# A change to a kernel

A Trainium2 kernel in raw Bass. Each change is traced through the code before it is run; then its result is given, and at the end why.

## The kernel

This version passes the check below. Parts that the changes do not touch are left out, as marked.

~~~python
import math
from contextlib import ExitStack
import numpy as np
import concourse.bass as bass
from concourse import mybir
F32 = mybir.dt.float32
BF16 = mybir.dt.bfloat16
I32 = mybir.dt.int32
F32R = mybir.dt.float32r
U32 = mybir.dt.uint32
ALU = mybir.AluOpType
ACT = mybir.ActivationFunctionType
AX = mybir.AxisListType.X
P = 128
B, S, D = 4, 1024, 256
# ... lines 16 to 18 left out
HALF = 512
# ... lines 20 to 97 left out
def load_group(sp, keep, dh, g):
    Q, K, PT, done = keep["Q"][g % 3], keep["K"][g % 3], keep["PT"], keep["qk_in"][g % 3]
    for buf, src, (one, two) in ((Q, PT[0], (0, dh)), (K, PT[1], (2 * dh, 0))):
# ... lines 101 to 106 left out
def project(nc, a, keep, sems, tag, ne, groups):
    ns = 64 // ne
    gb = groups // B
    w = D // gb
    X, ident, VA = keep["X"], keep["ident"], keep["VA"]
    PT, Q, K, parts, blank, out = (keep[k] for k in ("PT", "Q", "K", "parts", "qk_blank", "parts_out"))
    flat = keep["AO"][:].rearrange("p g t w -> p (g t w)")
    room = lambda k, n: flat[:, k:k + n]
    with ExitStack() as ctx:
# ... lines 116 to 139 left out
        with nc.Block() as block:
            @block.sync
            def _(sp):
# ... lines 143 to 146 left out
                for i in range(B // 2):
                    for u in range(N // 2):
# ... lines 149 to 151 left out
                        for p in range(2):
                            for h in range(2):
                                sp.dma_start(dst[p, bass.ds(2 * i + k, 1), c, h].rearrange("o s e t -> (o s) e t"),
                                             parts[u % 4][64 * h:64 * h + 64, p, :].bitcast(F32)).then_inc(out[u % 4], 16)
# ... lines 156 to 161 left out
            def _(pool):
                for k in range(3):
                    pool.memset(K[k][:].bitcast(F32), 1.0).then_inc(blank, 1)
# ... lines 165 to 169 left out
            def _(act):
# ... lines 171 to 176 left out
                def first(i, n):
# ... lines 178 to 180 left out
                    act.activation(parts[n // 2 % 4][:, 0, (n % 2) * HALF:(n % 2 + 1) * HALF],
# ... lines 182 to 197 left out
            def _(dve):
                dve.sem_inc(qk_read, 6)
                for k in range(3):
                    dve.memset(Q[k][:].bitcast(F32), 0.0).then_inc(blank, 1)
# ... lines 202 to 213 left out
                def subtract(i, n):
                    dve.wait_ge(hi, i * N + n + 1)
                    to, col = parts[n // 2 % 4], slice((n % 2) * HALF, (n % 2 + 1) * HALF)
# ... lines 217 to 258 left out
def attend(nc, a, keep, sems, tag, dh, groups, causal):
    gb = groups // B
# ... lines 261 to 263 left out
    VA, AO, ident, Q, K, ld, parts_out = (keep[k] for k in ("VA", "AO", "ident", "Q", "K", "qk_in", "parts_out"))
    RH = 64 if causal else 32
# ... lines 266 to 269 left out
    steps = [(q, t, max(0, t - 4 * q) * P if causal else 0) for q in range(2) for t in range(TB)
             if not causal or t < 4 * (q + 1)]
    diagonal = [causal and t >= 4 * q for q, t, _ in steps]
    ends = [max(n for n, st in enumerate(steps) if st[0] == q) for q in range(2)]
    pairs = []
    blocks = [(t, h) for t in range(TB) for h in range(2)]
    if causal:
        blocks = [(4, 0), (5, 0), (3, 0), (0, 0), (7, 1), (4, 1), (6, 0), (7, 0), (2, 0), (1, 0), (6, 1), (5, 1)]
    order = [(s, at) for s in (0, 2) for at in blocks] if causal else [(s, at) for at in blocks for s in (2, 0)]
    for s, (t, h) in order:
        keys = (t + 1) * P if causal else S
        n = min(HALF, keys - h * HALF)
        pairs.append((s, t, h, n, causal and h * HALF + n == keys))
    NS, NP2 = len(steps), len(pairs)
    LATE = 5
    BACK, HALVES = (2, 2) if causal else (1, 2)
    RING = BACK + 1
    assert NS * 4 % (4 * RING) == 0 and BACK < LATE
    assert NP2 == 2 * NS
# ... lines 289 to 291 left out
    with ExitStack() as ctx:
        m = Mem(nc, ctx)
        psM = [m.ps(f"{tag}_attn_psM{k}", 2 * HALF) for k in range(2)]
        psS = [m.ps(f"{tag}_attn_psS{k}", HALF) for k in range(4)]
        V = [m.sb(f"{tag}_attn_V{k}", [P, TB, vh, 32]) for k in range(3)]
        E = [keep["parts"][k // 4][:, k % 4 // 2, (k % 2) * HALF:(k % 2 + 1) * HALF].bitcast(F32) for k in range(4 * RING)]
        mask = m.sb(f"{tag}_attn_mask", [P, 2, P])
        if causal:
# ... lines 300 to 331 left out
        m_read = sems.sem(f"{tag}_attn_m_read")
# ... lines 333 to 337 left out
        def run(turn):
            for g in range(groups + 2):
                turn(At(g, None, 3), g < groups, 1 <= g <= groups, g >= 2)
        def cuts(g, n):
            return g.times(4 * sum(diagonal), 4 * sum(diagonal[:n]))
        def in_turn(new, last):
            return range(NS if new or last else LATE + BACK + 4)
        taken, left, s_at = [], [], {}
        for g in range(1, groups + 2):
            new, last, old = g < groups, g <= groups, g >= 2
            for n in in_turn(new, last):
                at = (g - 1, n - LATE) if n >= LATE else (g - 2, NS + n - LATE)
                summed = (g - 1, n - LATE - BACK) if n >= LATE + BACK else (g - 2, NS + n - LATE - BACK)
                live = 0 <= at[0] < groups
# ... lines 352 to 354 left out
                if 0 <= summed[0] < groups and (summed[1] == 0 or summed[1] - 1 in ends):
# ... lines 356 to 361 left out
                if 0 <= summed[0] < groups and summed[1] in ends:
# ... lines 363 to 381 left out
        def m_item(g, p):
            return g * NP2 + p, (g * NP2 + p) % 2
        with nc.Block() as block:
            @block.sync
            def _(sp):
                sp.dma_start(mask[:], a["causal"]).then_inc(maskin, 16)
                if shared == 2:
                    sp.dma_start(lam4[:], a[f"{tag}_lambda"].rearrange("(o k) d -> o k d", o=1).broadcast_to([P, 4, dh])).then_inc(lamin, 16)
                def turn(t, new, last, old):
                    if new and t.base >= 1:
# ... lines 392 to 397 left out
                    if last:
                        g = t + -1
                        sp.wait_ge(m_cut, g.times(2, 2))
                        for s in range(4):
                            c, r = head(s)
                            for j in range(2):
                                sp.dma_start(Q[g.slot][r + TOP + j:r + TOP + j + 1, c, :].bitcast(F32),
                                             mparts[g.slot][s * TB:(s + 1) * TB, j, :].bitcast(F32)).then_inc(mx[g.slot], 16)
                run(turn)
                for k in range(3):
                    n = len(range(k, groups, 3))
                    sp.wait_ge(mx[k], 128 * n)
            @block.gpsimd
            def _(pool):
# ... lines 412 to 450 left out
                def turn(t, new, last, old):
                    if new:
                        copy(t)
                    for n in in_turn(new, last):
# ... lines 455 to 464 left out
                pool.wait_ge(o_norm, 2 * groups)
            @block.scalar
            def _(act):
# ... lines 468 to 473 left out
                def exps(g, n):
                    q, kt, c0 = steps[n]
                    for s in range(4):
                        i, bank = s_item(g, n, s)
# ... lines 478 to 480 left out
                        act.activation(E[(4 * n + s) % (4 * RING)][:, c0:], psS[bank][:, c0:], ACT.Exp, scale=scale).then_inc(e_done, 1)
                def maxima(g):
                    i, bank = s_item("T", g)
# ... lines 484 to 487 left out
                    act.activation(mparts[k][:, 0, :], psS[bank][0:4 * TB, 0:P], ACT.Copy).then_inc(m_cut, 1)
                    act.activation(mT[k][:], psS[bank][0:4 * TB, 0:P], ACT.Copy).then_inc(e_done, 1)
                def back(g, q):
                    i, bank = s_item("B", g, q)
# ... lines 492 to 494 left out
                    act.activation(ob[q][:].rearrange("p t s c -> p (t s c)"), psS[bank][:], ACT.Copy).then_inc(e_done, 1)
                def evacuate(g, q):
                    act.wait_ge(o_done, NS * g + RING + ends[q] + 1)
                    act.activation(oT[q][:], psS[bank_of["O", g, q]][:], ACT.Copy).then_inc(e_done, 1)
                def turn(t, new, last, old):
                    for n in in_turn(new, last):
# ... lines 501 to 517 left out
            def _(dve):
                dve.memset(tops[:], LOWEST).then_inc(m_neg, 1)
                if causal:
# ... lines 521 to 539 left out
                def reduce(t, p):
                    s, qt, h, n, masked = pairs[p]
                    i, bank = m_item(t.base, p)
                    dve.wait_ge(m_done, i + 1)
                    if masked:
                        for j in range(2):
                            row = (s + j) * TB + qt
                            part = psM[bank][:, j * HALF:j * HALF + n]
                            last = dve.tensor_tensor_reduce(part, part, wide[:, HALF - n:], 1.0, LOWEST,
                                                            ALU.add, ALU.max, tops[:, row, h:h + 1])
                        last.then_inc(m_read, 1)
                        return
                    src = psM[bank][:].rearrange("p (s n) -> p s n", s=2)[:, :, 0:n]
                    dst = tops[:].rearrange("p (s t) h -> p s t h", s=4)[:, s:s + 2, qt, h]
                    dve.tensor_reduce(dst, src, AX, ALU.max).then_inc(m_read, 1)
                def combine(t):
                    dve.wait_ge(m_read, m_item(t.base, NP2 - 1)[0] + 1)
                    dve.tensor_reduce(negm[t.slot][:], tops[:], AX, ALU.max, negate=True).then_inc(m_neg, 1)
                def invert(g, q):
                    dve.wait_ge(e_done, freed["B", g, q])
                    if g >= 1:
                        dve.wait_ge(o_norm, 2 * (g - 1) + q + 1)
                    dve.reciprocal(rec[q][:], ob[q][:, :, :, DV]).then_inc(o_rec, 1)
                def turn(t, new, last, old):
                    if new:
                        dve.wait_ge(m_neg, t.times(1, 1))
                    for n in in_turn(new, last):
                        if new:
                            for p in (2 * n, 2 * n + 1):
                                reduce(t, p)
                        if shared == 2 and t.base == 0 and n == 2:
                            lambdas()
                        if shared == 2 and t.base == 0 and n == 6:
                            signs()
                        if old and n == 1:
                            invert(t.base - 2, 0)
                        if old and n == BACK1 + 2:
                            invert(t.base - 2, 1)
                    if new:
                        combine(t)
                run(turn)
            @block.tensor
            def _(pe):
                pe.sem_inc(o_done, RING)
                def score(g, n, s):
                    q, kt, c0 = steps[n]
                    c, r = head(s)
                    i, bank = s_item(g.base, n, s)
                    pe.wait_ge(e_done, order[g.base, n, s] + 1)
                    pe.matmul(psS[bank][:, c0:], K[g.slot][r:r + RH, c, kt * P:(kt + 1) * P],
                              Q[g.slot][r:r + RH, c, q * HALF + c0:(q + 1) * HALF], start=True, stop=True).then_inc(s_done, 1)
                def product(at, n, half):
                    g = At(at, None, 3)
                    q, kt, c0 = steps[n]
                    lo, hi = max(c0, half * HALF // HALVES), (half + 1) * HALF // HALVES
                    if lo >= hi:
                        return
                    if lo == c0:
                        if n == 0 or steps[n - 1][0] != q:
                            pe.wait_ge(e_done, order["O", at, q] + 1)
                        if n == 0:
                            pe.wait_ge(v_in, g.times(1, 1))
                        if diagonal[n]:
                            pe.wait_ge(e_cut, cuts(g, n + 1))
                        else:
                            pe.wait_ge(e_done, freed[at, n, 3])
                    for s in range(4):
                        last = pe.matmul(psS[bank_of["O", at, q]][32 * s:32 * s + 32, lo:hi], V[g.slot][:, kt, s // shared, :],
                                         E[(4 * n + s) % (4 * RING)][:, lo:hi], start=(kt == 0 and half == 0), stop=(n == ends[q]),
                                         skip_group_check=True)
                    if half == HALVES - 1:
                        last.then_inc(o_done, 1)
                def products(t, n, last, old, half):
                    j = n - LATE - BACK
                    if j >= 0 and last:
                        product(t.base - 1, j, half)
                    if j < 0 and old:
                        product(t.base - 2, NS + j, half)
                def turn_back(g, q):
                    i, bank = s_item("B", g, q)
                    pe.wait_ge(e_done, freed["O", g, q])
                    pe.wait_ge(e_done, order["B", g, q] + 1)
                    for j in range(4):
                        last = pe.transpose(psS[bank][:, j * P:(j + 1) * P], oT[q][:, j * P:(j + 1) * P], ident[:])
                    last.then_inc(s_done, 1)
                def most(t, p, j):
                    s, qt, h, n, _ = pairs[p]
                    i, bank = m_item(t.base, p)
                    if j == 1:
                        if i >= 2:
                            pe.wait_ge(m_read, i - 1)
                    c, r = head(s + j)
                    last = pe.matmul(psM[bank][:, j * HALF:j * HALF + n], Q[t.slot][r:r + TOP, c, qt * P:(qt + 1) * P],
# ... lines 633 to 638 stand in the diff
                    pe.wait_ge(e_done, order["T", g] + 1)
                    pe.transpose(psS[bank][0:4 * TB, 0:P], negm[g % 3][:], ident[:]).then_inc(s_done, 1)
                def turn(t, new, last, old):
                    if new:
                        pe.wait_ge(ld[t.slot], t.over(LD, LD))
                    for n in in_turn(new, last):
                        k = n - LATE
                        g, step = (t + -1, k) if k >= 0 else (t + -2, NS + k)
                        live = last if k >= 0 else old
                        if last and k == 0:
                            pe.wait_ge(mx[g.slot], g.over(128, 128))
                        for s in range(4):
                            if live:
# ... lines 652 to 657 stand in the diff
                            turn_maxima(t.base - 1)
                        if old and n == BACK1:
                            turn_back(t.base - 2, 1)
                        if last and n == BACK0:
                            turn_back(t.base - 1, 0)
                run(turn)
LAMBDA_INIT = 0.8 - 0.6 * math.exp(-0.3 * 12)
BLK = 4
def merge(nc, a, keep, sems, tag, groups, rms):
    gb = groups // B
    dense = groups == 1
    X, ident, AO = keep["X"], keep["ident"], keep["AO"]
    NB = NT // BLK
    SPAN = DC * BLK * P
    FIRST = 0 if dense else 2 if rms else 1
    LAG = FIRST + 2
    def block(t):
        b, q = divmod(t, TB // BLK)
        return AO[:, b * gb:(b + 1) * gb, q * BLK:(q + 1) * BLK, :]
    def turns(turn):
        for t in range(NB + LAG):
            turn(*(t - j if 0 <= t - j < NB else None for j in range(LAG + 1)))
    with ExitStack() as ctx:
        m = Mem(nc, ctx)
        sb = lambda name, shape, dt=F32: m.sb(f"{tag}_merge_{name}", shape, dt)
        two = lambda name, shape, dt=F32: [sb(f"{name}{k}", shape, dt) for k in range(2)]
        sem = lambda name: sems.sem(f"{tag}_merge_{name}")
        wo = sb("wo", [P, DC, D])
        eps = sb("eps", [P, 1])
        y, st, mv, sd, rs = two("y", [P, BLK, D]), two("st", [P, BLK, 6]), two("mv", [P, BLK, 2]), two("sd", [P, BLK]), two("rs", [P, BLK])
        psY = [m.ps(f"{tag}_merge_psY{k}", BLK * D) for k in range(2)]
        if not dense:
            hn = two("hn", [P, BLK, D])
            hT = two("hT", [P, BLK, DC, P])
            psT = [m.ps(f"{tag}_merge_psT{k}", SPAN) for k in range(2)]
        if rms:
            w = AO.shape[3]
            rw = sb("rw", [P, DV])
            sq, hm = (two(n, [P, gb, BLK, w]) for n in ("sq", "hm"))
            ss, sr, ri = (two(n, [P, BLK * H]) for n in ("ss", "sr", "ri"))
        loaded, const = sem("loaded"), sem("const")
        squared, rooted, meaned, scaled, weighed = sem("squared"), sem("rooted"), sem("meaned"), sem("scaled"), sem("weighed")
        turned, hT_in, y_done = sem("turned"), sem("hT_in"), sem("y_done")
        summed, deviated, normed, passed = sem("summed"), sem("deviated"), sem("normed"), sem("passed")
        heads = lambda x: x.rearrange("p g k (h d) -> p (g k h) d", d=DV)
        with nc.Block() as block_:
            @block_.sync
            def _(sp):
                sp.dma_start(wo[:], a[f"{tag}_wo"]).then_inc(loaded, 16)
                if rms:
                    sp.dma_start(rw[:], a["L1_attn_rms_weight"].rearrange("(o d) -> o d", o=1).broadcast_to([P, DV])).then_inc(loaded, 16)
            @block_.scalar
            def _(act):
                act.wait_ge(const, 1)
                def square(t):
                    if t >= 2:
                        act.wait_ge(meaned, t - 1)
                    act.activation(sq[t % 2][:], block(t), ACT.Square).then_inc(squared, 1)
                def root(t):
                    act.wait_ge(meaned, t + 1)
                    if t >= 2:
                        act.wait_ge(scaled, 2 * (t - 2) + 1)
                    act.activation(sr[t % 2][:], ss[t % 2][:], ACT.Sqrt, bias=eps[:], scale=1.0 / DV).then_inc(rooted, 1)
                def copy(t):
                    act.wait_ge(turned, t + 1)
                    if t >= 2:
                        act.wait_ge(y_done, t - 1)
                    act.activation(hT[t % 2][:].rearrange("p t c n -> p (t c n)"), psT[t % 2][:], ACT.Copy).then_inc(hT_in, 1)
                def deviation(t):
                    act.wait_ge(summed, 3 * t + 3)
                    if t >= 2:
                        act.wait_ge(normed, 2 * (t - 2) + 1)
                    act.activation(sd[t % 2][:], mv[t % 2][:, :, 1], ACT.Sqrt, bias=eps[:]).then_inc(deviated, 1)
                def turn(*at):
                    if rms and at[0] is not None:
                        square(at[0])
                    if not dense and at[FIRST] is not None:
                        copy(at[FIRST])
                    if rms and at[0] is not None:
                        root(at[0])
# ... lines 738 to 933 left out
def cross(nc, a, keep, sems):
# ... lines 935 to 941 left out
    with ExitStack() as ctx:
# ... lines 943 to 962 left out
        psS = [m.ps(f"x0_psS{k}", HALF) for k in range(2)]
# ... lines 964 to 980 left out
        with nc.Block() as block:
            @block.tensor
            def _(pe):
# ... lines 984 to 1013 left out
                def scores(u, pair):
# ... lines 1015 to 1017 left out
                    for hp in (2 * pair, 2 * pair + 1):
# ... lines 1019 to 1021 left out
                        pe.matmul(psS[hp % 2][:], KB[rows, c * B + u // PER, :, :].rearrange("p h k -> p (h k)"),
# ... lines 1023 to 1064 left out
            def _(act):
# ... lines 1066 to 1071 left out
                def exps(u, pair):
                    if pair % 2 == 0 and u >= 1:
                        act.wait_ge(o_made, 4 * (u - 1) + pair + 2)
                    for hp in (2 * pair, 2 * pair + 1):
                        act.wait_ge(s_done, 8 * u + hp + 1)
                        act.activation(E[:, hp, :], psS[hp % 2][:], ACT.Exp, scale=0.25).then_inc(e_done, 1)
# ... lines 1078 to 1263 left out
        chosen, before = two("chosen", [P, BLK, EX], BF16), two("before", [P, BLK, EX], BF16)
# ... lines 1265 to 1856 left out
def latent_attend(nc, a, keep, sems):
# ... lines 1858 to 1862 left out
    NS = len(STEPS)
    PAIRS = [(t, h) for t in range(TB) for h in range(2)] + [(None, None)]
    LATE = 5
    KEYS = S + P
# ... lines 1867 to 1893 left out
    with ExitStack() as ctx:
        m = Mem(nc, ctx)
        ring = lambda name, n, shape, dt=F32: [m.sb(f"x1_{name}{k}", shape, dt) for k in range(n)]
        Q, K = ring("Q", 3, [P, 2, S], F32R), ring("K", 3, [P, 2, KEYS], F32R)
# ... lines 1898 to 1907 left out
        psM = [m.ps(f"x1_psM{k}", 2 * HALF) for k in range(2)]
        psS = [m.ps(f"x1_psS{k}", HALF) for k in range(3)]
# ... lines 1910 to 1914 left out
        m_done, m_read, m_neg, m_cut = sem("m_done"), sem("m_read"), sem("m_neg"), sem("m_cut")
# ... lines 1916 to 1922 left out
        with nc.Block() as block:
            @block.sync
            def _(sp):
                def load(g):
# ... lines 1927 to 1931 left out
                    sp.dma_start(Q[k][:].bitcast(F32), QT.rearrange("j d n -> d j n")[rows, :, b * S:(b + 1) * S]).then_inc(ld[k], 16)
                    sp.dma_start(K[k][:, :, 0:S].bitcast(F32), KT.rearrange("j d n -> d j n")[rows, :, b * S:(b + 1) * S]).then_inc(ld[k], 16)
                    sp.dma_start(K[k][:, :, S:S + CTX].bitcast(F32), kTc[:, :, c, b, :].bitcast(F32)).then_inc(ld[k], 16)
# ... lines 1935 to 1952 left out
            def _(pool):
                for k in range(3):
                    pool.memset(K[k][:, :, S + CTX:].bitcast(F32), 0.0).then_inc(blank, 1)
# ... lines 1956 to 1991 left out
            def _(act):
                def exps(s):
# ... lines 1994 to 1999 left out
                    for h in range(2):
# ... lines 2001 to 2003 left out
                        act.activation(tile(s, h)[:], psS[i % 3][:], ACT.Exp, **bias).then_inc(e_done, 1)
                def maxima(g):
# ... lines 2006 to 2009 left out
                    act.activation(mT[g % 2][:], psS[i % 3][0:2 * TB, 0:P], ACT.Copy).then_inc(e_done, 1)
# ... lines 2011 to 2015 left out
                def totals(u):
# ... lines 2017 to 2020 left out
                    act.activation(zs[u % 2][:], psS[i % 3][:], ACT.Copy).then_inc(e_done, 1)
# ... lines 2022 to 2031 left out
            def _(dve):
                def reduce(g, p):
# ... lines 2034 to 2038 left out
                    src = psM[i % 2][:].rearrange("p (s n) -> p s n", s=2)
                    dst = tops[g % 2][:].rearrange("p (s t) h -> p s t h", s=2)
                    if t is None:
                        dve.tensor_reduce(dst[:, :, :, 2], src.rearrange("p s (t n) -> p s t n", t=TB), AX, ALU.max).then_inc(m_read, 1)
                    else:
                        dve.tensor_reduce(dst[:, :, t, h], src, AX, ALU.max).then_inc(m_read, 1)
                def combine(g):
                    if g >= 2:
                        dve.wait_ge(s_done, s_index["T", g - 2] + 1)
                    dve.wait_ge(m_read, m_index(g, len(PAIRS) - 1) + 1)
# ... lines 2049 to 2087 left out
            def _(pe):
# ... lines 2089 to 2093 left out
                def scores(s):
# ... lines 2095 to 2100 left out
                    banks = [psS[s_index["S", s, h] % 3] for h in range(2)]
                    for j, (x, y) in enumerate(PRODUCTS):
                        for h in range(2):
# ... lines 2104 to 2106 left out
                            pe.matmul(banks[h][:], K[k][rows, x, kt * P:(kt + 1) * P], Q[k][rows, y, cols],
                                      start=(j == 0), stop=False, skip_group_check=True)
                    for h in range(2):
                        rows = slice(LD * h, LD * h + LD)
                        pe.matmul(banks[h][:], ones[rows, :], top[g % 2][rows, cols], start=False, stop=True,
                                  skip_group_check=True).then_inc(s_done, 1)
                def maxima(g, p):
# ... lines 2114 to 2118 left out
                    if i >= 2:
                        pe.wait_ge(m_read, i - 1)
                    if t is None:
                        for h in range(2):
                            rows = slice(LD * h, LD * h + 1)
                            pe.matmul(psM[i % 2][:, h * HALF:(h + 1) * HALF], ones[rows, :],
                                      maskrow[rows, b * CTX:(b + 1) * CTX].unsqueeze(1).broadcast_to([1, TB, CTX]),
                                      start=True, stop=False, skip_group_check=True)
                        for qt in range(TB):
                            for j, (x, y) in enumerate(PRODUCTS):
                                for h in range(2):
                                    rows = slice(LD * h, LD * h + LD)
                                    last = pe.matmul(psM[i % 2][:, h * HALF + qt * CTX:h * HALF + (qt + 1) * CTX],
                                                     Q[k][rows, y, qt * P:(qt + 1) * P], K[k][rows, x, S:S + CTX],
                                                     start=False, stop=(j == 2), skip_group_check=True)
                        last.then_inc(m_done, 1)
                        return
                    for j, (x, y) in enumerate(PRODUCTS):
                        for h in range(2):
                            rows = slice(LD * h, LD * h + LD)
                            last = pe.matmul(psM[i % 2][:, h * HALF:(h + 1) * HALF], Q[k][rows, y, t * P:(t + 1) * P],
                                             K[k][rows, x, half * HALF:(half + 1) * HALF], start=(j == 0), stop=(j == 2),
                                             skip_group_check=True)
                    last.then_inc(m_done, 1)
                def turn_maxima(g):
# ... lines 2144 to 2146 left out
                    pe.transpose(psS[i % 3][0:2 * TB, 0:P], negm[g % 2][:], ident[:]).then_inc(s_done, 1)
                def product(s):
# ... lines 2149 to 2153 left out
                    for h in range(2):
                        v = VL[:, b * TB + kt, 2 * c + h, :] if kt < TB else Vc[:, b, 2 * c + h, :]
                        last = pe.matmul(psO[LD * h:LD * h + LD, :], v, tile(s, h)[:], start=(kt == 0), stop=(kt == TB),
                                         skip_group_check=True)
                    last.then_inc(o_done, 1)
                def totals(u):
                    i = s_index["Z", u]
                    free(i)
                    for h in range(2):
                        pe.wait_ge(sums[h], (u + 1) * NK)
                        last = pe.matmul(psS[i % 3][LD * h:LD * h + LD, :], onesz[:], acc[h][u % 2][:], start=True, stop=True,
                                         skip_group_check=True)
# ... lines 2166 to 2177 left out
HC = 4
# ... lines 2179 to 2182 left out
def choose(nc, a, keep, sems):
# ... lines 2184 to 2190 left out
    with ExitStack() as ctx:
# ... lines 2192 to 2234 left out
        with nc.Block() as block:
# ... lines 2236 to 2253 left out
            def _(pe):
# ... lines 2255 to 2296 left out
                for i in range(len(SHIFTS)):
                    pe.wait_ge(found, i + 1)
                    k = 0 if i < EXACT else 1
                    pe.matmul(psC[:, k:k + 1], same_row[:].rearrange("p r n -> p (r n)"), flag[:], start=(i in (0, EXACT)), stop=True,
                              skip_group_check=True).then_inc(summed, 1)
# ... lines 2302 to 2427 left out
def take(nc, a, keep, sems):
# ... lines 2429 to 2434 left out
    with ExitStack() as ctx:
# ... lines 2436 to 2441 left out
        psS = m.ps("f1t_psS", HC * HALF)
# ... lines 2443 to 2451 left out
        with nc.Block() as block:
            @block.tensor
            def _(pe):
                def spread(i):
                    b, h = i // 2, i % 2
                    pe.wait_ge(h_dve, 2 * i)
                    for c in range(HC):
                        last = pe.matmul(psS[:, c * HALF:(c + 1) * HALF], onehot[:, (b * HC + c) * P:(b * HC + c + 1) * P],
# ... lines 2460 to 2491 left out
            def _(dve):
                dve.memset(eps[:], LN_EPS).then_inc(const, 1)
                def masked(t):
# ... lines 2495 to 2498 left out
                    dve.tensor_tensor(hm[t % 2][:], HT[:, :, t * COLS:(t + 1) * COLS],
                                      psS[:].rearrange("p (c n) -> p c n", c=HC)[:, :, t % 2 * COLS:(t % 2 + 1) * COLS],
# ... lines 2501 to 2525 left out
def attention(nc, a, keep, sems, layer, dh, groups):
    with nc.cleanup_on_exit(), ExitStack() as own:
        w = 4 * DV * 16 // groups
        mem = Mem(nc, own)
        keep["VA"] = mem.sb(f"L{layer}_VA", [P, groups, TB, w])
        keep["AO"] = mem.sb(f"L{layer}_AO", [P, groups, TB, w])
        with ExitStack() as both:
            mem2 = Mem(nc, both)
            for name in ("Q", "K"):
                keep[name] = [mem2.sb(f"L{layer}_{name}{k}", [P, 2, S], F32R) for k in range(3)]
            keep["parts"] = [mem2.sb(f"L{layer}_parts{k}", [P, 2, S], F32R) for k in range(4)]
# ... lines 2537 to 2539 left out
            project(nc, a, keep, sems, f"L{layer}", dh // 2, groups)
            attend(nc, a, keep, sems, f"L{layer}", dh, groups, layer == 0)
        merge(nc, a, keep, sems, f"L{layer}", groups, layer == 1)
# ... lines 2543 to 2576 left out
def decoder(nc, a, stages=None):
    with ExitStack() as ctx:
        sems = Mem(nc, ctx)
        keep = {"X": sems.sb("X", [P, NT, D]), "ident": sems.sb("ident", [P, P]), "identb": sems.sb("identb", [P, P], BF16)}
        keep["PT"] = [nc.dram_tensor(f"parts_{n}", (2 * B * D, S), F32).ap() for n in "qk"]
# ... lines 2582 to 2586 left out
def layouts(x):
# ... lines 2588 to 2595 left out
    f["causal"] = np.ascontiguousarray(np.stack([upper, upper.T], 1)).astype(np.float32)
# ... lines 2597 to 2661 left out
~~~

## The check

Each version is built for the chip and then run in the instruction-level simulator with its race detector on. The run must end, and the outputs must be finite and agree with the reference within bounds. A version can fail by a data race, a semaphore race, a deadlock, NaN or inf, wrong values, a read of memory that it has not written, or a refusal by the build. The simulator fills memory that was never written with NaN and refuses most reads of bytes that still belong to an earlier tile.

## Change 1, to the kernel above

~~~diff
--- before.py
+++ after.py
@@ -633,6 +633,8 @@
                                      K[t.slot][r:r + TOP, c, h * HALF:h * HALF + n], start=True, stop=True)
                     if j == 0:
                         last.then_inc(m_done, 1)
+                def busy(bank):
+                    pe.matmul(bank, K[0][:, 0, 0:P], Q[0][:, 0, 0:HALF], start=True, stop=True, skip_group_check=True)
                 def turn_maxima(g):
                     i, bank = s_item("T", g)
                     pe.wait_ge(m_neg, g + 2)
@@ -652,6 +654,13 @@
                                 score(g, step, s)
                             if new:
                                 most(t, 2 * n + s // 2, 1 - s % 2)
+                            if new and not last and s % 2 == 1:
+                                for _ in range(pairs[2 * n + s // 2][3] // 256):
+                                    busy(psS[3][:])
+                            if causal and last and not new and s % 2 == 1:
+                                if n == 0 and s == 1:
+                                    pe.wait_ge(m_read, groups * NP2)
+                                busy(psM[0][:, 0:HALF])
                             if (s + 1) * HALVES % 4 == 0:
                                 products(t, n, last, old, (s + 1) * HALVES // 4 - 1)
                         if last and n == 0:
~~~

### Trace

1. Hunks in order.
 - Hunk 1 adds `busy(bank)`: a matmul reading `K[0][:, 0, 0:P]` and `Q[0][:, 0, 0:HALF]`, all 128 partitions, half c = 0, into a given PSUM bank, with no increment.
 - Hunk 2a: in a turn with `new and not last`, for s = 1 and 3, `busy(psS[3][:])` is issued n//256 times.
 - Hunk 2b: in a causal turn with `last and not new`, for s = 1 and 3, `busy(psM[0][:, 0:HALF])` is issued, once preceded by `pe.wait_ge(m_read, groups * NP2)`.

2. Operand legality. The stationary operand is 128 x 128 and the moving operand 128 x 512, both F32R in SBUF. The output is 512 fp32, one bank. `pool.memset(K[k][:]..., 1.0)` and `dve.memset(Q[k][:]..., 0.0)` in `project` give every row a value. Both names come from `keep`, so they are the same buffers. Nothing is unwritten here.

3. Hunk 2a runs only at base 0: `new` is g < groups and `last` is 1 <= g. There `live` is False for every n (`last` and `old` both False), so no `score` is issued. psS[3] has no consumer yet, and its next write comes from PE itself. The Trainium skill (PSUM) says matmuls start and complete in program order, so the later `start=True` write replaces the scratch. For pair lengths 128, 256, 384 and 512 the count is 0, 1, 1, 2, all legal.

4. Do the turn-0 reads of Q[0] race with a load? `pe.wait_ge(ld[t.slot], t.over(LD, LD))` with slot 0 precedes them. The sync writes of group 0's maxima rows wait for `m_cut` >= 2, which follows ACT's reading of the transpose in `turn_maxima(0)`. PE issues that transpose in turn 1, after every turn-0 busy, so those reads are finished. This closes.

5. Hunk 2b, the PSUM side. `m_read >= groups * NP2` means DVE has read every psM item, and no `most` follows, since `new` is False. psM[0] is free. Can the wait hang? `turn_maxima(groups - 1)` in the same n = 0 already needs `m_neg` from `combine`, which waits for the last `m_read`. DVE's inverts in turn groups - 1 depend on `turn_back` calls that PE issued by that turn. No cycle shows in the printed lines.

6. Hunk 2b, the SBUF side. In turn t = groups, which group sits in slot 0? The call's `groups` value is in left-out lines, but shapes fix it for the causal layer. `w = 4 * DV * 16 // groups` and, in `project`, `w = D // gb` = 1024 / groups, so DV = 16. RH = 64 gives 128 / 64 = 2 row bands times 2 halves = 4 heads a group. With 16 heads of width 16, that is 4 groups a batch and 16 groups. The last group is 15, and 15 % 3 = 0: slot 0 is the live group's slot.

7. Who writes Q[0] during that turn? Sync, with `last` True and g = 15, waits for `m_cut` >= 32, then issues `sp.dma_start(Q[g.slot][r + TOP + j:r + TOP + j + 1, c, :]...)` for s = 0..3, j = 0, 1. Four heads at 64 rows each need both values of c, so c = 0 is written, over all columns including 0:512.

8. Order against PE in turn 16:
 - n = 0: two busies, then `turn_maxima(15)`. These two precede the transpose and are safe.
 - ACT and GpSimd cut the maxima, `m_cut` reaches 32, and sync starts the eight DMAs.
 - n = 1, 2, 3, 4: eight more busies read Q[0] rows 0..127, including rows r + TOP + j.
 - n = 5: `if last and k == 0: pe.wait_ge(mx[g.slot], g.over(128, 128))`, the first wait on those DMAs.

 Does anything order the eight reads with the DMAs? The scores for n < 5 are group 14's, from slot 2, and wait on `e_done` only. `e_done` follows ACT, not the DMA. Nothing makes sync wait for these busies either. The reads and the writes overlap unordered.

9. From n = 5 onward the busies follow the `mx` wait and are read-only beside group 15's scores. The discarded result does not excuse the earlier reads: a race is judged by access, and psM[0] is never consumed, so values would stay right.

10. Forecast: the turn-0 filler closes. The last-turn filler at n = 1..4 reads Q[0] while the maxima rows of group 15 are written there by DMA. That lack of order holds on every schedule, so the race detector should report a data race. The one reservation is that groups = 16 is inferred from shapes.

Verdict before the run: it fails with a data race (chance of passing: 13 in 100).

### Result

The version failed with a data race.

~~~text
RaceCondition: Single-core race (core 0)
WRITE(L0_Q0) without proper synchronization with prior op READ(L0_Q0) which is PE instruction #3000, but this WRITE is only synchronized with PE instructions through #2990. The current op is SDMA packets on HWDGE queue of SP (qSPDynamicHW) engines 0,1,2,3,4,5,6,7 (#450 on engine 0).
Prior Instruction I-10376 :  PE Matmult out=[dt.float32@L0_attn_psM0_set:[[1024, 128], [1, 512]]] in=[dt.float32r@L0_Q0_set:[[2048, 128], [1, 512]], dt.float32r@L0_K0_set:[[2048, 128], [1, 128]]] start_tensor_calc=True stop_tensor_calc=True tile_size=(128, 128) tile_position=(0, 0) 
Current Instruction I-1306 :  SP DMACopy wait:S[L0_attn_m_cut]>=32 out=[dt.float32@L0_Q0_set+126976:[[2048, 1], [128, 8], [1, 128]]] in=[dt.float32@L0_attn_mparts0_set:[[256, 8], [1, 1], [1, 128]]] queue=qSPDynamicHW mode=Copy oob_is_err=True cce_op=AluOpType.bypass single_packet=False ant_dge_precooked=False  update:S[L0_attn_mx0]+=16
~~~

## Trying a fix

Step 8 found this: L0_Q0 is `Q[0]`, PE #3000 is a `busy` read, and the SP DMA waiting for L0_attn_m_cut>=32 is group 15's. Reading slot `t.slot` supplies idle operands: slot 1 in turn 16, where groups 15 and 14 hold 0 and 2; still slot 0 in turn 0.

~~~diff
--- before.py
+++ after.py
@@ -634,6 +634,6 @@
                     if j == 0:
                         last.then_inc(m_done, 1)
-                def busy(bank):
-                    pe.matmul(bank, K[0][:, 0, 0:P], Q[0][:, 0, 0:HALF], start=True, stop=True, skip_group_check=True)
+                def busy(t, bank):
+                    pe.matmul(bank, K[t.slot][:, 0, 0:P], Q[t.slot][:, 0, 0:HALF], start=True, stop=True, skip_group_check=True)
                 def turn_maxima(g):
                     i, bank = s_item("T", g)
@@ -657,9 +657,9 @@
                             if new and not last and s % 2 == 1:
                                 for _ in range(pairs[2 * n + s // 2][3] // 256):
-                                    busy(psS[3][:])
+                                    busy(t, psS[3][:])
                             if causal and last and not new and s % 2 == 1:
                                 if n == 0 and s == 1:
                                     pe.wait_ge(m_read, groups * NP2)
-                                busy(psM[0][:, 0:HALF])
+                                busy(t, psM[0][:, 0:HALF])
                             if (s + 1) * HALVES % 4 == 0:
                                 products(t, n, last, old, (s + 1) * HALVES // 4 - 1)
~~~

Slot 1 last held group 13, whose loads and maxima rows PE already awaited, and no group 16 exists to be loaded there. The last-turn reads then meet no DMA, while turn 0 keeps its operands. No wait, count or space changes. The remaining risk lies in left-out load lines and in layer 1, whose turn-0 filler may not have been reached before the reported race. Chance of passing: 90 in 100.

The patched version passed the check.

The run confirms that the last-turn fillers meet no write in slot 1 and that layer 1's turn-0 filler passes too; the patched version was not run on a chip. The patch cures the fault: it removes the shared operand, adds no wait and gives up no filler. Holding back the eight last-turn fillers until after the `mx` wait would also do, but would take them out of steps n = 1 to 4.

## Why change 1 failed

The message states the deciding rule: a write must be synchronized with the prior PE read of the same bytes. Before the change, `most` read only `r:r + TOP`, and group 15's scores followed the `mx` wait. On a chip only discarded data would vary: `psM[0]` has no reader after the last `m_read`. The Trainium skill (SBUF) gives DMA and engine accesses separate ports, which does not order them.

The trace in hindsight. The forecast was right. Steps 6 to 8 decided it, and they hold. The message's `m_cut` >= 32, beside a read by a `psM[0]` busy that only the last turn issues, settles the inferred 16 groups of step 6. The offset 126976 is 62 rows of 2048, so row 62 with c = 0 confirms step 7. Which of the eight busies is #3000 is not printed. Step 5 closed the deadlock question from printed lines with the DVE waits partly left out; the patched version keeps that wait and finishes.

To carry over. When filler matmuls read a live ring buffer, check every write into that slot, DMA row writes included, for an order against each filler; a wait that guards the real consumers does not cover fillers issued before it.
